# A change to a kernel

A Trainium2 kernel in raw Bass. Each change is traced through the code before it is run; then its result is given, and at the end why.

## The inputs

From the reference program:

~~~python
kernel_name = 'mk_sandwich_d1_jaxref_r8_5a1ea3'
~~~

The reference program's inputs, by name, type and shape:

~~~text
L0_attn_x: float32 [8, 512, 128]
L0_attn_ln_gamma: float32 [128]
L0_attn_ln_beta: float32 [128]
L0_attn_w_qkv: float32 [128, 3072]
L0_attn_w_out: float32 [1024, 128]
L0_ffn_centroids: float32 [8, 128]
L0_ffn_ln_g: float32 [8, 128]
L0_ffn_ln_b: float32 [8, 128]
L0_ffn_w1: float32 [8, 512, 128]
L0_ffn_b1: float32 [8, 512]
L0_ffn_w2: float32 [8, 128, 512]
L0_ffn_b2: float32 [8, 128]
~~~

## The kernel

This version passes the check below. Parts that the changes do not touch are left out, as marked.

~~~python
from contextlib import ExitStack
import numpy as np
import concourse.bass as bass
from concourse import mybir
F32 = mybir.dt.float32
F32R = mybir.dt.float32r
I32 = mybir.dt.int32
U32 = mybir.dt.uint32
ALU = mybir.AluOpType
ACT = mybir.ActivationFunctionType
AX = mybir.AxisListType
B, N, D = 8, 512, 128
H, DH = 16, 64
E, F = 8, 512
P = 128
EPS = 1e-5
SCALE = DH ** -0.5
NP = H // 2
PAIRS = B * NP
KT = N // P
TILES = B * KT
HALF = DH // 2
WC = 2 * P
FC = F // P
AHEAD = 5
BEHIND = 5
RING = 2 * KT
SLOTS = TILES + E - 1
CAP = B * N + P
ROWS = E * CAP + P
XH, XS, X1, ALPHA, REST, TOKEN, ROW = 0, D, 2 * D, 3 * D, 3 * D + 1, 3 * D + 2, 3 * D + 4
NO_TOKEN = 1 << 20
def sandwich_program(nc, x, wqk, wv, wo, rope, gb, cent_t, eg, eb, w1t, b1, w2t, b2, out):
    rows = nc.dram_tensor("rows", (ROWS, ROW), F32, kind="Internal").ap()
    den_row = nc.dram_tensor("den_row", (2, N), F32, kind="Internal").ap()
    rden_row = nc.dram_tensor("rden_row", (2, N), F32, kind="Internal").ap()
    ctx = ExitStack()
    with ctx:
        def sem(name):
            return ctx.enter_context(nc.semaphore(name))
        def keep(name, shape, dt=F32):
            return ctx.enter_context(nc.sbuf_tensor(name, shape, dt))
# ... lines 43 to 71 left out
        def at(name, shape, dt=F32):
            return attn.enter_context(nc.sbuf_tensor(name, shape, dt))
# ... lines 74 to 105 left out
        def ff(name, shape, dt=F32):
            return ffn.enter_context(nc.sbuf_tensor(name, shape, dt))
# ... lines 108 to 117 left out
        NB = 4
# ... lines 119 to 129 left out
        bank = [ctx.enter_context(nc.psum_tensor(f"bank{i}", [P, 512], F32)) for i in range(4)]
        st_ps = ctx.enter_context(nc.psum_tensor("st_ps", [P, 2, N], F32))
        mx_ps = ctx.enter_context(nc.psum_tensor("mx_ps", [P, 2, N], F32))
# ... lines 133 to 153 left out
        xt_in = sem("xt_in")
        wo_in = [sem("wo_in0"), sem("wo_in1")]
        qk_proj = sem("qk_proj")
# ... lines 157 to 195 left out
        q_route = sem("q_route")
        q_scat = sem("q_scat")
# ... lines 198 to 222 left out
        Q_STEPS = 15
        F_STEPS = 3
        def ge(eng, s, v):
            if isinstance(v, int) and v <= 0:
                return
            eng.wait_ge(s, v)
        def pairs(eng, body):
            body(0, True, False)
            body(1, True, False)
            with eng.Fori(2, BEHIND) as m:
                body(m, True, False)
            body(BEHIND, True, True)
            with eng.Fori(BEHIND + 1, TILES - AHEAD) as m:
                body(m, True, True)
            with eng.Fori(TILES - AHEAD, TILES - 2) as m:
                body(m, False, True)
            body(TILES - 2, False, True)
            body(TILES - 1, False, True)
        def m_is(m, value):
            return isinstance(m, int) and m == value
        def batch(m):
            return m // KT
        def slots(eng, step):
            def one(t, u):
                step(t, u % NB, lambda d: not isinstance(t, int) or 0 <= t + d < SLOTS)
# ... lines 248 to 255 left out
        def turn(t, u):
            return t // NB if isinstance(t, int) else (t - u) // NB
# ... lines 258 to 261 left out
        def _(sp):
            def load_x(T):
                ge(sp, p_v, 4 * T - 2)
                src = x_t[T] if isinstance(T, int) else x_t[bass.ds(T, 1)].rearrange("o p d -> p (o d)")
                sp.dma_start(xraw[:, :], src).then_inc(x_in, 16)
# ... lines 267 to 271 left out
            for T in range(1, AHEAD):
                load_x(T)
            def stage_qk(j, r, p):
                ge(sp, qk_proj, 2 * j - 2)
                sp.dma_start(wqk_st[:, r, :].bitcast(F32), wqk_all[:, p, :].bitcast(F32)).then_inc(qk_in[r], 16)
            def stage_v(j, r, p):
                ge(sp, v_proj, j - 1)
                sp.dma_start(wv_st[:, r, :], wv[p]).then_inc(wv_in[r], 16)
            def stage_out(j, r, p):
                ge(sp, out_mm, j - 1)
                sp.dma_start(wo_st[:, r, :], wo[p]).then_inc(wo_in[r], 16)
            def stage_x(m):
                ge(sp, v_proj, 2 * m)
                sp.wait_ge(p_xt, KT * batch(m) + KT)
                sp.dma_start(xt_st[:, :], xt[:, bass.ds(batch(m) % 2 * N, N)]).then_inc(xt_in, 16)
            def swap(j):
                sp.wait_ge(rope_read, 4 * j + 4)
                for q in range(4):
                    to, fr = q * HALF, (q ^ 1) * HALF
                    sp.dma_start(rope_w[to:to + HALF, :, :], rope_s[fr:fr + HALF, :, :]).then_inc(swap_in, 16)
            def den_spread(n):
                sp.wait_ge(den_copied, n + 1)
                for h in range(2):
                    sp.dma_start(den_row[h:h + 1, :], den_sb[h * DH:h * DH + 1, :]).then_inc(den_out, 16)
                sp.wait_ge(den_out, 32 * (n + 1))
                sp.dma_start(den8[:, :], den_row.rearrange("h (p c) -> (h p) c", c=8)).then_inc(den8_in, 16)
            def rden_spread(n):
                ge(sp, o_norm, n)
                sp.wait_ge(den_recip, n + 1)
                sp.dma_start(rden_row.rearrange("h (p c) -> (h p) c", c=8), rden8[:, :]).then_inc(rden_out, 16)
                sp.wait_ge(rden_out, 16 * (n + 1))
                for h in range(2):
                    sp.dma_start(rden[h * DH:(h + 1) * DH, :], rden_row[h:h + 1, :].to_broadcast([DH, N])).then_inc(rden_in, 16)
            def load_q(Q):
                ge(sp, q_scat, 16 * Q)
                sp.dma_start(pay[:, 0, X1:X1 + D], x_t[bass.ds(Q, 1)].rearrange("o p d -> p (o d)")).then_inc(q_in, 16)
            def body(m, prep, post):
                first = isinstance(m, int) and m == 0
                last = isinstance(m, int) and m == TILES - 1
                half = NP // 2
                for r in range(2):
                    n = 2 * m + r
                    if not r and prep:
                        load_x(m + AHEAD)
                    if not r and post:
                        load_q(m - BEHIND)
                    if not last:
                        swap(n + 2)
                    if not (first and not r):
                        den_spread(n - 1)
                    if r and not last:
                        stage_x(m + 1)
                    if not (isinstance(m, int) and m >= TILES - 2):
                        stage_qk(n + 4, r, (m + 2) % half * 2 + r)
                    if not first:
                        stage_out(n - 1, 1 - r, (m + r - 1) % half * 2 + 1 - r)
                    if not (last or m_is(m, TILES - 2) and r):
                        stage_v(n + 3, 1 - r, (m + 1 + r) % half * 2 + 1 - r)
                    if not (first and not r):
                        rden_spread(n - 1)
            for n in (0, 1):
                sp.wait_ge(s_whi, n + 1)
                sp.wait_ge(s_wlo, n + 1)
                stage_qk(n, n, n)
            stage_x(0)
            for n in (0, 1):
                stage_v(n, n, n)
                stage_out(n, n, n)
            swap(0)
            for n in (2, 3):
                sp.wait_ge(s_whi, NP)
                sp.wait_ge(s_wlo, NP)
                stage_qk(n, n - 2, n)
                if n == 2:
                    swap(1)
                    stage_v(2, 0, 2)
            sp.dma_start(w1s[:, :, :], w1t.rearrange("e d f -> d e f")).then_inc(s_ew, 16)
            sp.dma_start(w2s[:, :, :, :], w2t.rearrange("e (c p) d -> p e c d", p=P)).then_inc(s_ew, 16)
            sp.dma_start(egb[:, 0, :], eg).then_inc(s_ew, 16)
            sp.dma_start(egb[:, 1, :], eb).then_inc(s_ew, 16)
            sp.dma_start(cts[:, :], cent_t).then_inc(s_ew, 16)
            pairs(sp, body)
            den_spread(PAIRS - 1)
            stage_out(PAIRS - 1, 1, NP - 1)
            sp.wait_ge(q_scat, 16 * (TILES - BEHIND))
            for k in range(BEHIND):
                sp.dma_start(pay[:, k, X1:X1 + D], x_t[TILES - BEHIND + k]).then_inc(q_in, 16)
            rden_spread(PAIRS - 1)
            sp.wait_ge(out_read, PAIRS)
            sp.dma_start(b1s[:, :, :], b1.rearrange("(o e) f -> o e f", o=1).to_broadcast([P, E, F])).then_inc(s_eb, 16)
            sp.dma_start(b2s[:, :, :], b2.rearrange("(o e) f -> o e f", o=1).to_broadcast([P, E, D])).then_inc(s_eb, 16)
            sp.wait_ge(r_p, 2)
            sp.dma_start(rows[E * CAP:ROWS, :], fill[:, :]).then_inc(s_dummy, 16)
            sp.wait_ge(s_route, 1)
            sp.wait_ge(q_scat, 16 * TILES)
            sp.wait_ge(s_dummy, 16)
            sp.wait_ge(s_fill, 16 * E)
# ... lines 369 to 383 left out
        def _(pool):
            g = nc.gpsimd
            order = [0]
            def link(ins):
                order[0] += 1
                ins.then_inc(s_gc, 1)
                pool.wait_ge(s_gc, order[0])
            g.memset(ident[:, :], 0.0)
            g.memset(upper[:, :], 1.0)
# ... lines 393 to 411 left out
            def rstd(src, dst, stat, own, done, i):
                pool.wait_ge(stat, i + 1)
                g.tensor_tensor(dst, src, eps[:, :], ALU.add).then_inc(own, 1)
                pool.wait_ge(own, i + 1)
                g.tensor_tensor(dst, dst, minus_half[:, :], ALU.pow).then_inc(done, 1)
            def p_rs(T, i):
                rstd(pst[:, 7:8], prs[:, i:i + 1], p_stat, p_g, p_rstd, 2 * T + i)
            def q_rs(Q, i, k=0):
                rstd(stats[:, k, 7:8], rstd_q[:, k, 0:1], q_stat, q_g, q_rstd, Q * 3 + i)
            def low_x(T):
                pool.wait_ge(p_hi, T + 1)
                at_ = bass.ds(T % RING * P, P)
                g.tensor_tensor(xt_lo[:, at_], xt[:, at_], xt_hi[:, at_].bitcast(F32), ALU.subtract).then_inc(p_lo, 1)
            def low_weights(p):
                pool.wait_ge(s_whi, p + 1)
                g.tensor_tensor(wqk_all[:, p, WC:2 * WC], w_land[:, p, :], wqk_all[:, p, 0:WC].bitcast(F32),
                                ALU.subtract).then_inc(s_wlo, 1)
            for T in range(AHEAD):
                p_rs(T, 0)
                p_rs(T, 1)
                low_x(T)
                if T < 2:
                    low_weights(T)
            for p in range(2, NP):
                low_weights(p)
            def add_rope(j):
                pool.wait_ge(swap_in, 64 * (j + 1))
                ge(pool, hi_done, 6 * j)
                ge(pool, lo_done, 4 * j)
                g.tensor_tensor(roped[:, :, :], rope_c[:, :, :], rope_w[:, :, :], ALU.add).then_inc(rope_added, 1)
            def add_probs(n, r, kt, routed=None):
                if kt == 1:
                    ge(pool, den_mm, n - 1)
                else:
                    pool.wait_ge(pool_sum, 3 * n + kt - 1)
                if routed is not None:
                    pool.wait_ge(q_route, routed)
                pool.wait_ge(exp_done, 8 * n + 2 * kt + 2)
                first = probs[:, r, :, 0, :] if kt == 1 else psums[:, r, :, :]
                g.tensor_tensor(psums[:, r, :, :], first, probs[:, r, :, kt, :], ALU.add).then_inc(pool_sum, 1)
            def normalise(n, r):
                pool.wait_ge(rden_in, 32 * (n + 1))
                pool.wait_ge(o_copied, n + 1)
                ge(pool, out_mm, n)
                g.tensor_tensor(onorm[:, :], osb[:, r, :], rden[:, :], ALU.mult).then_inc(o_norm, 1)
            def scatter(k=0):
                g.indirect_dma_start(out=rows, out_offset=bass.IndirectOffsetOnAxis(ap=pos[:, k:k + 1], axis=0),
                                     in_=pay[:, k, :], in_offset=None).then_inc(q_scat, 16)
            def body(m, prep, post):
                first = isinstance(m, int) and m == 0
                last = isinstance(m, int) and m == TILES - 1
                T, Q = m + AHEAD, m - BEHIND
                for r in range(2):
                    n = 2 * m + r
                    if not r and prep:
                        p_rs(T, 0)
                    if not r and post:
                        q_rs(Q, 0)
                    if not first:
                        normalise(n - 2, r)
                    add_probs(n, r, 1)
                    if not r and post:
                        q_rs(Q, 1)
                    if not r and prep:
                        p_rs(T, 1)
                    if not last:
                        add_rope(n + 2)
                    add_probs(n, r, 2)
                    if r and prep:
                        low_x(T)
                    if not r and post:
                        q_rs(Q, 2)
                    add_probs(n, r, 3, Q + 1 if r and post else None)
                    if r and post:
                        scatter()
            add_rope(0)
            add_rope(1)
            pairs(pool, body)
            normalise(PAIRS - 2, 0)
            normalise(PAIRS - 1, 1)
            for i in range(3):
                for k in range(BEHIND):
                    pool.wait_ge(q_stat, 3 * (TILES - BEHIND) + i * BEHIND + k + 1)
                    g.tensor_tensor(rstd_q[:, k, 0:1], stats[:, k, 7:8], eps[:, :], ALU.add).then_inc(q_g, 1)
                    pool.wait_ge(q_g, 3 * (TILES - BEHIND) + i * BEHIND + k + 1)
                    g.tensor_tensor(rstd_q[:, k, 0:1], rstd_q[:, k, 0:1], minus_half[:, :], ALU.pow).then_inc(q_rstd, 1)
            for k in range(BEHIND):
                pool.wait_ge(q_route, TILES - BEHIND + k + 1)
                scatter(k)
            pool.wait_ge(out_read, PAIRS)
            g.memset(fill[:, :], 0.0).then_inc(r_p, 1)
            pool.wait_ge(r_p, 1)
            g.memset(fill[:, TOKEN:TOKEN + 1], float(NO_TOKEN)).then_inc(r_p, 1)
            pool.wait_ge(r_p, 2)
            pool.wait_ge(s_route, 1)
            for e in range(E):
                g.indirect_dma_start(out=rows, out_offset=bass.IndirectOffsetOnAxis(ap=fpos[:, e:e + 1], axis=0),
                                     in_=fill[:, :], in_offset=None).then_inc(s_fill, 16)
            def step(t, u, on):
                if on(-3):
                    pool.wait_ge(f_res, t - 2)
                    pool.wait_ge(f_tok, t - 2)
                if on(-1):
                    w = (u - 1) % NB
                    pool.wait_ge(f_stat, t)
                    g.tensor_tensor(frs[:, w, 0:1], fst[:, w, 7:8], eps[:, :], ALU.add).then_inc(f_g, 1)
                    pool.wait_ge(f_g, t)
                    g.tensor_tensor(frs[:, w, 0:1], frs[:, w, 0:1], minus_half[:, :], ALU.pow).then_inc(f_rstd, 1)
                if on(-3):
# ... lines 521 to 524 left out
                if on(-2):
                    w = (u - 2) % NB
                    pool.wait_ge(f_norm, t - 1)
                    g.tensor_tensor(ores[:, w, :], yrow[:, w, :], rest_in[:, w, X1 - XS:X1 - XS + D], ALU.add)\
                     .then_inc(f_res, 1)
            slots(pool, step)
        @block.scalar
        def _(act):
# ... lines 533 to 536 left out
            def high_x(T):
                act.wait_ge(p_xt, T + 1)
                at_ = bass.ds(T % RING * P, P)
                a.activation(xt_hi[:, at_], xt[:, at_], ACT.Copy).then_inc(p_hi, 1)
# ... lines 541 to 546 left out
            def copy_v(j, r):
                act.wait_ge(v_proj, j + 1)
                ge(act, av_done, j - 1)
                a.activation(vals[:, r].rearrange("p k d -> p (k d)"), scr0[:, :], ACT.Copy).then_inc(v_read, 1)
# ... lines 551 to 554 left out
            def copy_den(n):
                act.wait_ge(den_mm, n + 1)
                ge(act, den_out, 32 * n)
                a.activation(den_sb[:, :], aux_ps[:, :], ACT.Copy).then_inc(den_copied, 1)
            def split_q(j, r):
                act.wait_ge(rope_added, j + 1)
                ge(act, st_mm, 8 * (j - 1))
                for h in range(2):
                    src = roped[h * DH:(h + 1) * DH, 0, :]
                    a.activation(qq[0:DH, r, 0, h, :], src, ACT.Copy).then_inc(hi_done, 1)
                    a.activation(qq[DH:P, r, 0, h, :], src, ACT.Copy).then_inc(hi_done, 1)
            def split_k(j, r):
                for h in range(2):
                    half = slice(h * DH, (h + 1) * DH)
                    for c in range(2):
                        ins = a.activation(kk[half, r, c, h, :], roped[half, 1, :], ACT.Copy)
                    ins.then_inc(hi_done, 1)
            def exps(n, r, kt):
                for h in range(2):
                    act.wait_ge(st_mm, 8 * n + 2 * kt + h + 1)
                    if kt == 0 and h == 0:
                        ge(act, av_done, n - 1)
                        ge(act, pool_sum, 3 * (n - 1))
                    a.activation(probs[:, r, h, kt, :], st_ps[:, h, :], ACT.Exp, scale=SCALE).then_inc(exp_done, 1)
            def exp_alpha(Q, k=0):
                act.wait_ge(q_mx, Q + 1)
                a.activation(rt[:, k, 1:2], rt[:, k, 0:1], ACT.Exp, scale=-1.0).then_inc(q_ea, 1)
            def body(m, prep, post):
                first = isinstance(m, int) and m == 0
                last = isinstance(m, int) and m == TILES - 1
                for r in range(2):
                    n = 2 * m + r
                    more = not (last and r)
                    if not (first and not r):
                        copy_o(n - 1, 1 - r)
                    exps(n, r, 0)
                    if not (first and not r):
                        copy_den(n - 1)
                    exps(n, r, 1)
                    if more:
                        copy_v(n + 1, 1 - r)
                    if r and prep:
                        high_x(m + AHEAD)
                    exps(n, r, 2)
                    exps(n, r, 3)
                    if not last:
                        split_q(n + 2, r)
                        split_k(n + 2, r)
                    if r and post:
                        exp_alpha(m - BEHIND)
            split_q(0, 0)
            split_k(0, 0)
            copy_v(0, 0)
            split_q(1, 1)
            split_k(1, 1)
            pairs(act, body)
            copy_o(PAIRS - 1, 1)
            copy_den(PAIRS - 1)
            for k in range(BEHIND):
                exp_alpha(TILES - BEHIND + k, k)
            def step(t, u, on):
                if on(0):
# ... lines 617 to 621 left out
        def _(dve):
            v = nc.vector
            def stat(src, st, own):
                v.bn_stats(st[:, 0:6], src).then_inc(own, 1)
            def aggregate(st, done):
                v.bn_aggr(st[:, 6:8], st[:, 0:6]).then_inc(done, 1)
            def p_first(T):
                dve.wait_ge(x_in, 16 * (T + 1))
                ge(dve, p_rstd, 2 * T)
                stat(xraw[:, :], pst, p_v)
            def p_second(T):
                dve.wait_ge(p_rstd, 2 * T + 1)
                v.tensor_scalar(xn[:, 0, :], xraw[:, :], pst[:, 6:7], prs[:, 0:1], ALU.subtract, ALU.mult).then_inc(p_v, 1)
                dve.wait_ge(p_v, 4 * T + 2)
                stat(xn[:, 0, :], pst, p_v)
            def p_stats(T, i):
                dve.wait_ge(p_v, 4 * T + 1 + 2 * i)
            def p_mean():
                aggregate(pst, p_stat)
            def p_third(T):
                dve.wait_ge(p_rstd, 2 * T + 2)
                ge(dve, p_tr, T)
                v.tensor_scalar(xn[:, 1, :], xn[:, 0, :], pst[:, 6:7], prs[:, 1:2], ALU.subtract, ALU.mult).then_inc(p_v, 1)
            def p_fourth(T, m):
                dve.wait_ge(p_tr, T + 1)
                if m is not None:
                    dve.wait_ge(qk_proj, 4 * m + 4)
                    dve.wait_ge(xt_in, 16 * (m + 1))
                v.tensor_scalar(xt[:, bass.ds(T % RING * P, P)], aux_ps[:, 0:P], gbs[:, 0:1], gbs[:, 1:2],
                                ALU.mult, ALU.add).then_inc(p_xt, 1)
            for r in range(2):
                v.memset(kk[DH:P, r, 1, 0, :].bitcast(F32), 0.0)
                v.memset(kk[0:DH, r, 1, 1, :].bitcast(F32), 0.0).then_inc(s_clear, 1)
            v.memset(acc[:, :, :], 0.0).then_inc(s_clear, 1)
            dve.wait_ge(s_clear, 3)
            for r in range(2):
                v.memset(kk[DH:DH + KT, r, 1, 0, :].bitcast(F32), 1.0)
                v.memset(kk[0:KT, r, 1, 1, :].bitcast(F32), 1.0).then_inc(s_clear, 1)
            dve.wait_ge(s_const, 32)
            dve.wait_ge(s_gconst, 1)
            for T in range(AHEAD):
                p_first(T)
                p_stats(T, 0)
# ... lines 665 to 668 left out
                p_third(T)
                p_fourth(T, None)
            def rope_products(j, t):
                dve.wait_ge(qk_proj, 2 * j + t + 1)
                ge(dve, rope_added, j)
                ge(dve, swap_in, 64 * j)
                ps = (scr0, scr1)[t]
                v.tensor_tensor(rope_s[:, t, :], ps[:, :], cs[:, 1, :], ALU.mult).then_inc(rope_read, 1)
                v.tensor_tensor(rope_c[:, t, :], ps[:, :], cs[:, 0, :], ALU.mult).then_inc(rope_read, 1)
            def lay_max(j, r):
                dve.wait_ge(t_done, j + 1)
                ge(dve, st_mm, 8 * (j - 1))
                for h, half in ((0, slice(DH, P)), (1, slice(0, DH))):
                    v.tensor_tensor(qq[half, r, 1, h, :].rearrange("p (k n) -> p k n", k=KT),
                                    aux_ps[half, 0:P].rearrange("p (o n) -> p o n", o=1).to_broadcast([DH, KT, P]),
                                    cs[half, 2, :].rearrange("p (k n) -> p k n", k=KT), ALU.mult)\
                     .then_inc(mask_done, 1)
            def low_parts(j, r):
                dve.wait_ge(hi_done, 6 * j + 4)
                ge(dve, st_mm, 8 * (j - 1))
                for h in range(2):
                    half = slice(h * DH, (h + 1) * DH)
                    v.tensor_tensor(qq[half, r, 1, h, :], roped[half, 0, :], qq[half, r, 0, h, :].bitcast(F32),
                                    ALU.subtract).then_inc(lo_done, 1)
                dve.wait_ge(hi_done, 6 * j + 6)
                for h in range(2):
                    half = slice(h * DH, (h + 1) * DH)
                    under = slice((1 - h) * DH, (2 - h) * DH)
                    v.tensor_tensor(kk[under, r, 0, h, :], roped[half, 1, :], kk[half, r, 0, h, :].bitcast(F32),
                                    ALU.subtract).then_inc(lo_done, 1)
            def maxima(j, i):
                if i == 0:
                    ge(dve, t_done, j)
                dve.wait_ge(max_mm, 8 * j + i + 1)
                column = i % 2 * DH + i // 2
                v.tensor_reduce(mxp[:, column:column + 1], mx_ps[:, i % 2, :], AX.X, ALU.max).then_inc(max_read, 1)
            def recip(n):
                dve.wait_ge(den8_in, 16 * (n + 1))
                ge(dve, rden_out, 16 * n)
                v.reciprocal(rden8[:, :], den8[:, :]).then_inc(den_recip, 1)
            def add_out(n, b):
                dve.wait_ge(out_mm, n + 1)
                ge(dve, out_read, n)
                here = acc[:, :, :].rearrange("p t d -> p (t d)")[:, bass.ds(b % 2 * N, N)]
                v.tensor_tensor(here, here, scr1[:, :], ALU.add).then_inc(out_read, 1)
            def q_tile(Q, k, at_, num):
# ... lines 715 to 718 left out
                def mine(i, ins):
                    ins.then_inc(q_v, 1)
                    dve.wait_ge(q_v, at_(i))
                def stats_of(i):
                    dve.wait_ge(q_v, at_((1, 5, 6)[i]))
                def mean():
                    aggregate(st, q_stat)
                def a0(added):
                    dve.wait_ge(out_read, added)
                    ge(dve, q_scat, 16 * Q if k == 0 else 16 * (TILES - BEHIND))
                    stat(here, st, q_v)
                def a1():
                    dve.wait_ge(q_rstd, num(0) + 1)
                    mine(2, v.tensor_scalar(tm, here, st[:, 6:7], rs, ALU.subtract, ALU.mult))
                    dve.wait_ge(q_in, 16 * (Q + 1) if k == 0 and not isinstance(Q, int) or k == 0 and Q < TILES - BEHIND else 16 * TILES)
                    v.tensor_tensor(xa, xa, tm, ALU.add).then_inc(q_v, 1)
                    v.tensor_copy(here, nothing[:, :]).then_inc(q_v, 1)
                    dve.wait_ge(q_v, at_(4))
                    stat(xa, st, q_v)
                def a2():
                    dve.wait_ge(q_rstd, num(1) + 1)
                    ge(dve, q_xst, Q if k == 0 else 0)
                    v.tensor_scalar(xb, xa, st[:, 6:7], rs, ALU.subtract, ALU.mult).then_inc(q_xs, 1)
                    dve.wait_ge(q_xs, Q + 1)
                    stat(xb, st, q_v)
# ... lines 744 to 746 left out
                def copy_xs(transposed):
                    dve.wait_ge(q_xst, transposed)
                    v.tensor_copy(xst[:, k, :], aux_ps[:, 0:P]).then_inc(q_xsc, 1)
                def expert(c, ready):
                    dve.wait_ge(q_aff, ready)
                    af = aux_ps[:, c:c + E]
                    v.tensor_reduce(rt[:, k, 0:1], af, AX.X, ALU.max).then_inc(q_mx, 1)
                    dve.wait_ge(q_mx, Q + 1)
                    mine(8, v.tensor_scalar(ra[:, k, 0, :], af, rt[:, k, 0:1], float(2 * E), ALU.is_lt, ALU.mult))
                    mine(9, v.tensor_tensor(ra[:, k, 0, :], ra[:, k, 0, :], iota8[:, :], ALU.add))
                    mine(10, v.tensor_reduce(rt[:, k, 2:3], ra[:, k, 0, :], AX.X, ALU.min))
                    v.tensor_scalar(oh[:, k, :], iota8[:, :], rt[:, k, 2:3], None, ALU.is_equal).then_inc(q_oh, 1)
                def place(c, ready):
                    dve.wait_ge(q_ea, Q + 1)
                    mine(11, v.tensor_scalar(rt[:, k, 3:4], rt[:, k, 1:2], 1.0, None, ALU.add))
                    mine(12, v.reciprocal(pay[:, k, ALPHA:ALPHA + 1], rt[:, k, 3:4]))
                    v.tensor_scalar(pay[:, k, REST:REST + 1], pay[:, k, ALPHA:ALPHA + 1], -1.0, 1.0, ALU.mult, ALU.add)
                    v.tensor_copy(pay[:, k, TOKEN:TOKEN + 2], token[:, 0:1].to_broadcast([P, 2]))
                    dve.wait_ge(q_rank, ready)
                    mine(13, v.tensor_tensor(ra[:, k, 0, :], base[:, :], aux_ps[:, c:c + E], ALU.add))
                    v.tensor_tensor(base[:, :], base[:, :], aux_ps[:, c + E:c + 2 * E], ALU.add)
                    v.tensor_scalar(token[:, :], token[:, :], float(P), None, ALU.add)
                    mine(14, v.tensor_tensor(ra[:, k, 1, :], ra[:, k, 0, :], oh[:, k, :], ALU.mult))
                    mine(15, v.tensor_reduce(rt[:, k, 4:5], ra[:, k, 1, :], AX.X, ALU.add))
                    v.tensor_copy(pos[:, k:k + 1], rt[:, k, 4:5]).then_inc(q_route, 1)
                return a0, a1, a2, a3, copy_xs, expert, place, stats_of, mean
            def body(m, prep, post):
                first = isinstance(m, int) and m == 0
                last = isinstance(m, int) and m == TILES - 1
                T, Q = m + AHEAD, m - BEHIND
                if post:
                    a0, a1, a2, a3, copy_xs, expert, place, stats_of, mean = q_tile(
                        Q, 0, lambda i: Q * Q_STEPS + i, lambda i: Q * 3 + i)
                n, r = 2 * m, 0
                def both(i, between):
                    if prep and i < 2:
                        p_stats(T, i)
                    if post:
                        stats_of(i)
                    between()
                    if prep and i < 2:
                        p_mean()
                    if post:
                        mean()
                lay_max(n, r)
                if not last:
                    rope_products(n + 2, 0)
                    rope_products(n + 2, 1)
                maxima(n + 1, 0)
                maxima(n + 1, 1)
                if not first:
                    recip(n - 1)
                if prep:
                    p_first(T)
                if post:
                    a0(2 * m - 2)
                both(0, lambda: maxima(n + 1, 2))
                maxima(n + 1, 3)
                if post:
                    a1()
                if prep:
                    p_second(T)
                both(1, lambda: maxima(n + 1, 4))
                maxima(n + 1, 5)
                if post:
                    a2()
                if prep:
                    p_third(T)
                both(2, lambda: maxima(n + 1, 6))
                if not first:
                    add_out(n - 2, batch(m - 1))
                maxima(n + 1, 7)
                if not last:
                    low_parts(n + 2, r)
                if post:
                    a3()
                n, r = 2 * m + 1, 1
                lay_max(n, r)
                if not last:
                    rope_products(n + 2, 0)
                    rope_products(n + 2, 1)
                    maxima(n + 1, 0)
                    maxima(n + 1, 1)
                recip(n - 1)
                if prep:
                    p_fourth(T, m)
                if not last:
                    maxima(n + 1, 2)
                if post:
                    copy_xs(Q + 1)
                if not last:
                    maxima(n + 1, 3)
                    maxima(n + 1, 4)
                if post:
                    expert(0, Q + 1)
                if not last:
                    maxima(n + 1, 5)
                if not first:
                    add_out(n - 2, batch(m - 1))
                if not last:
                    maxima(n + 1, 6)
                if post:
                    place(0, Q + 1)
                if not last:
                    maxima(n + 1, 7)
                    low_parts(n + 2, r)
            rope_products(0, 0)
            rope_products(0, 1)
            low_parts(0, 0)
            rope_products(1, 0)
            rope_products(1, 1)
            for i in range(2 * KT):
                maxima(0, i)
            low_parts(1, 1)
            pairs(dve, body)
            recip(PAIRS - 1)
            add_out(PAIRS - 2, B - 1)
            add_out(PAIRS - 1, B - 1)
            done = TILES - BEHIND
            tiles = [q_tile(done + k, k, lambda i, k=k: done * Q_STEPS + AT[i][k], lambda i, k=k: done * 3 + i * BEHIND + k)
                     for k in range(BEHIND)]
            AT, count = {}, 0
            for part_ in ((1,), (2, 3, 4, 5), (6,), (7,), (8, 9, 10), (11, 12, 13, 14, 15)):
                for k in range(BEHIND):
# ... lines 871 to 873 left out
            for i in range(3):
                for t in tiles:
                    t[i](PAIRS) if i == 0 else t[i]()
                for t in tiles:
                    t[7](i)
# ... lines 879 to 892 left out
            def over(ap, n):
                return ap.rearrange("p (e o) -> p e o", o=1).to_broadcast([P, ap.shape[-1], n])
            def under(ap, n):
                return ap.rearrange("p (o e) -> p o e", o=1).to_broadcast([P, n, ap.shape[-1]])
            dve.wait_ge(q_route, TILES)
            link(v.tensor_tensor(ex[:, 0, :], base[:, :], first_row[:, :], ALU.subtract))
            link(v.tensor_tensor(cmp[:, :, :], over(ex[:, 0, :], TILES), under(iota128[:, :], E), ALU.is_gt))
# ... lines 900 to 922 left out
            v.tensor_copy(tdest[:, :], sl[:, 3, :])
            v.tensor_scalar(fpos[:, :], base[:, :], part[:, 0:1], None, ALU.add).then_inc(s_route, 1)
            dve.wait_ge(s_route, 1)
            dve.wait_ge(s_eb, 32)
            def which(t):
                return dve.value_load(texp[0:1, bass.ds(t, 1)], min_val=0, max_val=E - 1)
# ... lines 929 to 977 left out
        def _(pe):
            t_ = nc.tensor
            def p_turn(T):
                pe.wait_ge(p_v, 4 * T + 4)
                t_.transpose(aux_ps[:, 0:P], xn[:, 1, :], ident[:, :]).then_inc(p_tr, 1)
# ... lines 983 to 989 left out
            def project(r, b, kind):
# ... lines 991 to 994 left out
                t_.matmul(ps[:, :], qk_cols(r, 0, kind), xt_hi[:, cols], start=False, stop=True)\
                  .then_inc(qk_proj, 1)
            def project_q(j, half, r, b):
                pe.wait_ge(qk_in[r], 16 * (half + 1))
                pe.wait_ge(p_lo, KT * b + KT)
                ge(pe, v_read, j - 1)
                ge(pe, rope_read, 4 * j - 2)
                project(r, b, 0)
            def project_k(j, r, b):
                ge(pe, out_read, j - 4)
                ge(pe, rope_read, 4 * j)
                project(r, b, 1)
            def project_v(j, half, r, reads, staged):
                pe.wait_ge(rope_read, reads)
                ge(pe, v_read, j)
                pe.wait_ge(wv_in[r], 16 * (half + 1))
                pe.wait_ge(xt_in, 16 * staged)
                for k in range(KT):
                    ins = t_.matmul(scr0[:, k * P:(k + 1) * P], xt_st[:, k * P:(k + 1) * P], wv_st[:, r, :],
                                    start=True, stop=True)
                ins.then_inc(v_proj, 1)
            def max_scores(j, r, i):
                if i == 0:
                    pe.wait_ge(hi_done, 6 * j + 6)
                    pe.wait_ge(lo_done, 4 * j + 4)
                ge(pe, max_read, 8 * j + i - 1)
                qt, h = i // 2, 1 - i % 2
                t_.matmul(mx_ps[:, i % 2, :], qq[:, r, 0, h, qt * P:(qt + 1) * P], kk[:, r, 0, h, :],
                          start=True, stop=True).then_inc(max_mm, 1)
            def turn_max(j):
                pe.wait_ge(max_read, 8 * j + 8)
                ge(pe, den_copied, j - 1)
                t_.transpose(aux_ps[:, 0:P], mxp[:, :], ident[:, :]).then_inc(t_done, 1)
            def scores(n, r, kt):
                if kt == 0:
                    pe.wait_ge(mask_done, 2 * n + 2)
                for h in range(2):
                    ge(pe, exp_done, 8 * n + 2 * kt + h - 1)
                    ks = slice(kt * P, (kt + 1) * P)
                    t_.matmul(st_ps[:, h, :], kk[:, r, 0, h, ks], qq[:, r, 0, h, :], start=True, stop=False)
                    t_.matmul(st_ps[:, h, :], kk[:, r, 1, h, ks], qq[:, r, 1, h, :], start=False, stop=True)\
                      .then_inc(st_mm, 1)
            def weigh(n, r, kt):
                if kt == 0:
                    pe.wait_ge(v_read, n + 1)
                    ge(pe, o_copied, n)
                pe.wait_ge(exp_done, 8 * n + 2 * kt + 2)
                for h in range(2):
                    ins = t_.matmul(o_ps[h * DH:(h + 1) * DH, :], vals[:, r, kt, h * DH:(h + 1) * DH],
                                    probs[:, r, h, kt, :], start=(kt == 0), stop=(kt == KT - 1))
                if kt == KT - 1:
                    ins.then_inc(av_done, 1)
            def denominators(n, r, laid):
                pe.wait_ge(mask_done, laid)
                pe.wait_ge(pool_sum, 3 * n + 3)
                for h in range(2):
                    ins = t_.matmul(aux_ps[h * DH:(h + 1) * DH, :], ones[:, 0:DH], psums[:, r, h, :], start=True, stop=True)
                ins.then_inc(den_mm, 1)
            def project_out(n, half, r, reads):
                pe.wait_ge(o_norm, n + 1)
                pe.wait_ge(wo_in[r], 16 * (half + 1))
                pe.wait_ge(rope_read, reads)
                ge(pe, out_read, n)
                for k in range(KT):
                    ins = t_.matmul(scr1[:, k * P:(k + 1) * P], onorm[:, k * P:(k + 1) * P], wo_st[:, r, :],
                                    start=True, stop=True)
                ins.then_inc(out_mm, 1)
            def q_turn(Q, k=0):
                pe.wait_ge(q_xs, Q + 1)
                t_.transpose(aux_ps[:, 0:P], pay[:, k, XS:XS + D], ident[:, :]).then_inc(q_xst, 1)
            def q_affinity(Q, k=0, c=0):
                pe.wait_ge(q_xsc, Q + 1)
                t_.matmul(aux_ps[:, c:c + E], xst[:, k, :], cts[:, :], start=True, stop=True).then_inc(q_aff, 1)
            def q_ranks(Q):
                pe.wait_ge(q_oh, Q + 1)
                t_.matmul(aux_ps[:, 0:E], upper[:, :], oh[:, 0, :], start=True, stop=True)
                t_.matmul(aux_ps[:, E:2 * E], ones[:, :], oh[:, 0, :], start=True, stop=True).then_inc(q_rank, 1)
            def body(m, prep, post):
                first = isinstance(m, int) and m == 0
                last = isinstance(m, int) and m == TILES - 1
                T, Q = m + AHEAD, m - BEHIND
                for r in range(2):
                    n = 2 * m + r
                    more = not (last and r)
                    def maxi(*which_):
                        if more:
                            for i in which_:
                                max_scores(n + 1, 1 - r, i)
                    if not r and not first:
                        if post and not m_is(m, BEHIND):
                            pe.wait_ge(q_route, Q)
                        pe.wait_ge(p_xt, T if prep else TILES)
                    turn_max(n)
                    if not last:
                        project_q(n + 2, m + 1, r, batch(m + 1))
                        project_k(n + 2, r, batch(m + 1))
                    maxi(0, 1)
                    scores(n, r, 0)
                    if not (first and not r):
                        denominators(n - 1, 1 - r, 2 * n + 2)
                    maxi(2)
                    scores(n, r, 1)
                    if r and prep:
                        pe.wait_ge(den_copied, n)
                        p_turn(T)
                    weigh(n, r, 0)
                    maxi(3)
                    if r and post:
                        pe.wait_ge(den_copied, n)
                        if prep:
                            pe.wait_ge(p_xt, T + 1)
                        q_turn(Q)
                    if more:
                        project_v(n + 1, m + r, 1 - r, PAIRS * 4 if last else 4 * n + 10, m + r + 1)
                    scores(n, r, 2)
                    weigh(n, r, 1)
                    maxi(4)
                    if r and post:
                        q_affinity(Q)
                    scores(n, r, 3)
                    weigh(n, r, 2)
                    maxi(5)
                    if not first:
                        project_out(n - 2, m - 1, r, PAIRS * 4 if last else 4 * n + 12)
                    maxi(6)
                    weigh(n, r, 3)
                    if r and post:
                        q_ranks(Q)
                    maxi(7)
            dve_ready = 5
            pe.wait_ge(s_clear, dve_ready)
            project_q(0, 0, 0, 0)
            project_k(0, 0, 0)
            project_q(1, 0, 1, 0)
            project_k(1, 1, 0)
            project_v(0, 0, 0, 6, 1)
            for i in range(2 * KT):
                max_scores(0, 0, i)
            pairs(pe, body)
            end = PAIRS - 1
            pe.wait_ge(q_route, TILES - BEHIND)
            denominators(end, 1, 2 * PAIRS)
            project_out(end - 1, TILES - 1, 0, 4 * PAIRS)
            project_out(end, TILES - 1, 1, 4 * PAIRS)
            pe.wait_ge(den_copied, PAIRS)
            done = TILES - BEHIND
            for k in range(BEHIND):
                ge(pe, q_xsc, done + k)
# ... lines 1143 to 1153 left out
            def which(t):
                return pe.value_load(texp[0:1, bass.ds(t, 1)], min_val=0, max_val=E - 1)
# ... lines 1156 to 1182 left out
def rope_constants():
# ... lines 1184 to 1188 left out
    tables[0] = np.tile(cos, (4, 1))
# ... lines 1190 to 1194 left out
def kernel(L0_attn_x, L0_attn_ln_gamma, L0_attn_ln_beta, L0_attn_w_qkv, L0_attn_w_out, L0_ffn_centroids,
# ... lines 1196 to 1216 left out
    args = [nc.dram_tensor(k, a.shape, mybir.dt.from_np(a.dtype), kind="ExternalInput").ap() for k, a in arrays.items()]
    args.append(nc.dram_tensor("out", (B, N, D), F32, kind="ExternalOutput").ap())
# ... lines 1219 to 1221 left out
~~~

## The check

Each version is built for the chip and then run in the instruction-level simulator with its race detector on. The run must end, and the outputs must be finite and agree with the reference within bounds. A version can fail by a data race, a semaphore race, a deadlock, NaN or inf, wrong values, a read of memory that it has not written, or a refusal by the build. The simulator fills memory that was never written with NaN and refuses most reads of bytes that still belong to an earlier tile.

## Change 1, to the kernel above

~~~diff
--- before.py
+++ after.py
@@ -22,7 +22,7 @@
 HALF = DH // 2
 WC = 2 * P
 FC = F // P
-AHEAD = 5
+AHEAD = 6
 BEHIND = 5
 RING = 2 * KT
 SLOTS = TILES + E - 1
@@ -313,22 +313,22 @@
                     n = 2 * m + r
                     if not r and prep:
                         load_x(m + AHEAD)
+                    if not m_is(m, TILES - 2) and not last:
+                        stage_qk(n + 4, r, (m + 2) % half * 2 + r)
+                    if r and not last:
+                        stage_x(m + 1)
+                    if not (first and not r):
+                        den_spread(n - 1)
                     if not r and post:
                         load_q(m - BEHIND)
-                    if not last:
-                        swap(n + 2)
-                    if not (first and not r):
-                        den_spread(n - 1)
-                    if r and not last:
-                        stage_x(m + 1)
-                    if not (isinstance(m, int) and m >= TILES - 2):
-                        stage_qk(n + 4, r, (m + 2) % half * 2 + r)
+                    if not (last or m_is(m, TILES - 2) and r):
+                        stage_v(n + 3, 1 - r, (m + 1 + r) % half * 2 + 1 - r)
                     if not first:
                         stage_out(n - 1, 1 - r, (m + r - 1) % half * 2 + 1 - r)
-                    if not (last or m_is(m, TILES - 2) and r):
-                        stage_v(n + 3, 1 - r, (m + 1 + r) % half * 2 + 1 - r)
                     if not (first and not r):
                         rden_spread(n - 1)
+                    if not (last or m_is(m, TILES - 2) and r):
+                        swap(n + 3)
             for n in (0, 1):
                 sp.wait_ge(s_whi, n + 1)
                 sp.wait_ge(s_wlo, n + 1)
@@ -345,6 +345,7 @@
                 if n == 2:
                     swap(1)
                     stage_v(2, 0, 2)
+            swap(2)
             sp.dma_start(w1s[:, :, :], w1t.rearrange("e d f -> d e f")).then_inc(s_ew, 16)
             sp.dma_start(w2s[:, :, :, :], w2t.rearrange("e (c p) d -> p e c d", p=P)).then_inc(s_ew, 16)
             sp.dma_start(egb[:, 0, :], eg).then_inc(s_ew, 16)
@@ -439,13 +440,11 @@
                 ge(pool, hi_done, 6 * j)
                 ge(pool, lo_done, 4 * j)
                 g.tensor_tensor(roped[:, :, :], rope_c[:, :, :], rope_w[:, :, :], ALU.add).then_inc(rope_added, 1)
-            def add_probs(n, r, kt, routed=None):
+            def add_probs(n, r, kt):
                 if kt == 1:
                     ge(pool, den_mm, n - 1)
                 else:
                     pool.wait_ge(pool_sum, 3 * n + kt - 1)
-                if routed is not None:
-                    pool.wait_ge(q_route, routed)
                 pool.wait_ge(exp_done, 8 * n + 2 * kt + 2)
                 first = probs[:, r, :, 0, :] if kt == 1 else psums[:, r, :, :]
                 g.tensor_tensor(psums[:, r, :, :], first, probs[:, r, :, kt, :], ALU.add).then_inc(pool_sum, 1)
@@ -463,30 +462,38 @@
                 T, Q = m + AHEAD, m - BEHIND
                 for r in range(2):
                     n = 2 * m + r
+                    if not first:
+                        normalise(n - 2, r)
+                    scattered = not r and post and not m_is(m, BEHIND)
+                    if scattered:
+                        pool.wait_ge(q_route, Q)
+                    if not last:
+                        add_rope(n + 2)
+                    elif scattered:
+                        add_probs(n, r, 1)
+                    if scattered:
+                        scatter()
                     if not r and prep:
                         p_rs(T, 0)
                     if not r and post:
                         q_rs(Q, 0)
-                    if not first:
-                        normalise(n - 2, r)
-                    add_probs(n, r, 1)
+                    if not (last and scattered):
+                        add_probs(n, r, 1)
                     if not r and post:
                         q_rs(Q, 1)
                     if not r and prep:
                         p_rs(T, 1)
-                    if not last:
-                        add_rope(n + 2)
-                    add_probs(n, r, 2)
                     if r and prep:
                         low_x(T)
+                    add_probs(n, r, 2)
                     if not r and post:
                         q_rs(Q, 2)
-                    add_probs(n, r, 3, Q + 1 if r and post else None)
-                    if r and post:
-                        scatter()
+                    add_probs(n, r, 3)
             add_rope(0)
             add_rope(1)
             pairs(pool, body)
+            pool.wait_ge(q_route, TILES - BEHIND)
+            scatter()
             normalise(PAIRS - 2, 0)
             normalise(PAIRS - 1, 1)
             for i in range(3):
@@ -590,18 +597,18 @@
                     exps(n, r, 0)
                     if not (first and not r):
                         copy_den(n - 1)
-                    exps(n, r, 1)
                     if more:
                         copy_v(n + 1, 1 - r)
+                    exps(n, r, 1)
                     if r and prep:
                         high_x(m + AHEAD)
                     exps(n, r, 2)
                     exps(n, r, 3)
+                    if r and post:
+                        exp_alpha(m - BEHIND)
                     if not last:
                         split_q(n + 2, r)
                         split_k(n + 2, r)
-                    if r and post:
-                        exp_alpha(m - BEHIND)
             split_q(0, 0)
             split_k(0, 0)
             copy_v(0, 0)
@@ -645,8 +652,8 @@
             def p_fourth(T, m):
                 dve.wait_ge(p_tr, T + 1)
                 if m is not None:
-                    dve.wait_ge(qk_proj, 4 * m + 4)
-                    dve.wait_ge(xt_in, 16 * (m + 1))
+                    dve.wait_ge(qk_proj, 4 * m + 8)
+                    dve.wait_ge(xt_in, 16 * (m + 2))
                 v.tensor_scalar(xt[:, bass.ds(T % RING * P, P)], aux_ps[:, 0:P], gbs[:, 0:1], gbs[:, 1:2],
                                 ALU.mult, ALU.add).then_inc(p_xt, 1)
             for r in range(2):
@@ -725,7 +732,6 @@
                     aggregate(st, q_stat)
                 def a0(added):
                     dve.wait_ge(out_read, added)
-                    ge(dve, q_scat, 16 * Q if k == 0 else 16 * (TILES - BEHIND))
                     stat(here, st, q_v)
                 def a1():
                     dve.wait_ge(q_rstd, num(0) + 1)
@@ -789,32 +795,33 @@
                     if post:
                         mean()
                 lay_max(n, r)
-                if not last:
-                    rope_products(n + 2, 0)
-                    rope_products(n + 2, 1)
                 maxima(n + 1, 0)
-                maxima(n + 1, 1)
-                if not first:
-                    recip(n - 1)
                 if prep:
                     p_first(T)
                 if post:
                     a0(2 * m - 2)
-                both(0, lambda: maxima(n + 1, 2))
+                both(0, lambda: maxima(n + 1, 1))
+                maxima(n + 1, 2)
+                if not first:
+                    add_out(n - 2, batch(m - 1))
                 maxima(n + 1, 3)
                 if post:
                     a1()
                 if prep:
                     p_second(T)
                 both(1, lambda: maxima(n + 1, 4))
+                if not first:
+                    recip(n - 1)
                 maxima(n + 1, 5)
+                if not last:
+                    rope_products(n + 3, 0)
                 if post:
                     a2()
                 if prep:
                     p_third(T)
                 both(2, lambda: maxima(n + 1, 6))
-                if not first:
-                    add_out(n - 2, batch(m - 1))
+                if not last:
+                    rope_products(n + 3, 1)
                 maxima(n + 1, 7)
                 if not last:
                     low_parts(n + 2, r)
@@ -823,15 +830,14 @@
                 n, r = 2 * m + 1, 1
                 lay_max(n, r)
                 if not last:
-                    rope_products(n + 2, 0)
-                    rope_products(n + 2, 1)
                     maxima(n + 1, 0)
                     maxima(n + 1, 1)
-                recip(n - 1)
                 if prep:
                     p_fourth(T, m)
                 if not last:
                     maxima(n + 1, 2)
+                if not first:
+                    add_out(n - 2, batch(m - 1))
                 if post:
                     copy_xs(Q + 1)
                 if not last:
@@ -839,17 +845,18 @@
                     maxima(n + 1, 4)
                 if post:
                     expert(0, Q + 1)
+                recip(n - 1)
                 if not last:
                     maxima(n + 1, 5)
-                if not first:
-                    add_out(n - 2, batch(m - 1))
-                if not last:
+                    if not m_is(m, TILES - 2):
+                        rope_products(n + 3, 0)
                     maxima(n + 1, 6)
+                    if not m_is(m, TILES - 2):
+                        rope_products(n + 3, 1)
+                    maxima(n + 1, 7)
+                    low_parts(n + 2, r)
                 if post:
                     place(0, Q + 1)
-                if not last:
-                    maxima(n + 1, 7)
-                    low_parts(n + 2, r)
             rope_products(0, 0)
             rope_products(0, 1)
             low_parts(0, 0)
@@ -858,6 +865,8 @@
             for i in range(2 * KT):
                 maxima(0, i)
             low_parts(1, 1)
+            rope_products(2, 0)
+            rope_products(2, 1)
             pairs(dve, body)
             recip(PAIRS - 1)
             add_out(PAIRS - 2, B - 1)
@@ -1085,10 +1094,9 @@
                             pe.wait_ge(q_route, Q)
                         pe.wait_ge(p_xt, T if prep else TILES)
                     turn_max(n)
-                    if not last:
-                        project_q(n + 2, m + 1, r, batch(m + 1))
-                        project_k(n + 2, r, batch(m + 1))
                     maxi(0, 1)
+                    if more:
+                        project_v(n + 1, m + r, 1 - r, PAIRS * 4 if last else 4 * n + 10, m + r + 1)
                     scores(n, r, 0)
                     if not (first and not r):
                         denominators(n - 1, 1 - r, 2 * n + 2)
@@ -1098,29 +1106,32 @@
                         pe.wait_ge(den_copied, n)
                         p_turn(T)
                     weigh(n, r, 0)
+                    if not first:
+                        project_out(n - 2, m - 1, r, PAIRS * 4 if last else 4 * n + 12)
                     maxi(3)
+                    scores(n, r, 2)
                     if r and post:
                         pe.wait_ge(den_copied, n)
                         if prep:
                             pe.wait_ge(p_xt, T + 1)
                         q_turn(Q)
-                    if more:
-                        project_v(n + 1, m + r, 1 - r, PAIRS * 4 if last else 4 * n + 10, m + r + 1)
-                    scores(n, r, 2)
                     weigh(n, r, 1)
                     maxi(4)
+                    scores(n, r, 3)
                     if r and post:
                         q_affinity(Q)
-                    scores(n, r, 3)
                     weigh(n, r, 2)
                     maxi(5)
-                    if not first:
-                        project_out(n - 2, m - 1, r, PAIRS * 4 if last else 4 * n + 12)
+                    later = not (last or m_is(m, TILES - 2) and r)
+                    if later:
+                        project_q(n + 3, m + 1 + r, 1 - r, batch(m + 1 + r))
                     maxi(6)
+                    if later:
+                        project_k(n + 3, 1 - r, batch(m + 1 + r))
                     weigh(n, r, 3)
+                    maxi(7)
                     if r and post:
                         q_ranks(Q)
-                    maxi(7)
             dve_ready = 5
             pe.wait_ge(s_clear, dve_ready)
             project_q(0, 0, 0, 0)
@@ -1130,6 +1141,8 @@
             project_v(0, 0, 0, 6, 1)
             for i in range(2 * KT):
                 max_scores(0, 0, i)
+            project_q(2, 1, 0, 0)
+            project_k(2, 0, 0)
             pairs(pe, body)
             end = PAIRS - 1
             pe.wait_ge(q_route, TILES - BEHIND)
~~~

### Trace

1. The diff in order.
- AHEAD 5 to 6: ring slots of `xt`, `xt_hi` and `xt_lo`, and the loop splits.
- SP: `stage_qk`, `stage_x`, `den_spread` first, `load_q` later, `swap(n + 3)` last; `swap(2)` before the loop.
- Pool: `scatter()` moves to the next tile, `add_rope` goes early, `add_probs` loses its `routed` wait, and a scatter follows the loop.
- ScalarE: `copy_v` and `exp_alpha` go earlier.
- DVE: `p_fourth` bounds rise, `a0` loses `q_scat`, `rope_products(n + 3)` runs one pair further ahead, `add_out`, `recip` and `place` move.
- PE: `project_v` and `project_out` go earlier, `project_q/k(n + 3)` go late, pair 2 is projected before the loop.

2. Does AHEAD = 6 break the tile ranges? The bodies are 0, 1, loop 2..4, 5, loop 6..25, loop 26..29, 30, 31. `prep` covers m = 0..25, so T = 6..31, and the prologue takes 0..5. Every tile appears once.

3. Does T = m+6 overwrite a ring slot still in use? RING is 8, so the old tile is m-2. Its batch ends at half m+1 at the latest. `qk_proj >= 4m+8` means pairs 0..2m+3, hence halves through m+1; `xt_in >= 16(m+2)` means `stage_x` 0..m+1. At m = 2, T = 8 takes slot 0 after qk_proj 16, the eight pairs of batch 0. `high_x` and `low_x` follow through `p_xt` and `p_hi`. The higher bounds close it.

4. Can `p_fourth` starve? qk_proj 4m+8 comes from `project_k(2m+3)` in PE's r = 0 half. `stage_x(m+1)` waits `v_proj 2m+2`, from `project_v(2m+1)` in r = 0. Both come before DVE's r = 1 `p_fourth`. PE's r = 1 `project_v` needs the same stage_x, which SP issues after `stage_qk(n+4)`; that waits qk_proj 2n+6, pair n+2, projected an iteration earlier.

5. Is the input of the late projections present? `project_q(n+3)` at r = 1 has half m+2. For m+2 = 28, m = 26, p_lo must be 32; `low_x(31)` ran at m = 25. For m = 2, p_lo 8 comes from T = 7 at m = 1. The weight ring is 1-r, half m+1+r, and `qk_in` matches: pair 3 waits qk_in[1] 32, pair 4 waits qk_in[0] 48.

6. scr0 (PSUM). The order is q(n+2), v(n+1), q(n+3). `project_v(n+1)` waits rope_read 4n+10, exactly the end of `rope_products(n+2, 0)`; at n = 0 that is 10, reached by the new prologue call. `project_q(n+3)` waits v_read n+2, the copy of V for n+1. Each write follows the last read.

7. scr1. The order is k(n+2), out(n-2), k(n+3). `project_out` waits rope_read 4n+12, pair n+2 complete, with the last tile capped at 256. `project_k(j)` waits out_read j-4 = n-1, produced by `add_out(n-2)`, and rope_read 4j. The unchanged constants fit.

8. Rope chain. `swap(2)` waits rope_read 12; DVE gives that after rope_added 2 and swap_in 128; PE's `project_q(2)` needs v_read 1 and qk_in[0] 32, both from prologue work. In iteration n, `add_rope(n+2)` needs swap_in 64(n+3), issued at the end of SP iteration n-1, and hi_done 6(n+2), lo_done 4(n+2) from iteration n-1. `rope_products(n+3)` then waits rope_added n+3 and SP's swap follows. Last trip: m = 30, r = 0 handles pair 63; r = 1 is excluded on PE, DVE and SP alike. `rope_w` is rewritten only after rope_products(j) waited for add_rope(j-1). Counts agree.

9. Cycle through SP, DVE and Pool? In r = 0, SP's `load_q` waits q_scat 16Q. Pool scatters Q-1 after `normalise(n-2)`, `q_route Q` and `add_rope(n+2)`, all fed by iteration n-1. `den_spread(n-1)` waits ScalarE after `exps(n, 0)`, which needs `scores(n, 0)`. DVE's `a1` waits q_in, then gives `recip(n-1)`, which SP's `rden_spread` needs after load_q. `stage_out(n-1)` waits out_mm n-1; its `project_out(n-2)` needs o_norm n-1 from Pool's start. No edge returns.

10. Tile r = 1: low_x now precedes `add_probs(…, 2)`. It needs high_x, thus p_fourth, thus p_turn, which PE issues before weigh 0. None needs the third probability sum. `exp_alpha` before the splits needs `expert` and q_aff; scores 3 and q_affinity need only exps through kt = 2. `place` after `low_parts` waits q_ea and q_rank, neither dependent on place. It ends before PE reuses `aux_ps`, through `q_route, Q` at the next m.

11. Last tile on Pool: the `elif scattered` branch does add_probs 1 first and the later call is skipped, so pool_sum still rises by 3. The final `scatter()` waits q_route 27 and q_scat totals 16·27 before SP's tail loads. At m = 5 `scattered` is false, so Q = 0 goes out at m = 6. Scatter count is 26 in bodies, 1 after, 5 in the drain: 32.

12. What did the deleted `ge(dve, q_scat, 16 * Q …)` protect? Scatter Q-1 reads `pay[:, 0, :]` and `pos`. The write of `xa` follows `q_in 16(Q+1)`, whose load waited q_scat 16Q; xb, ALPHA, TOKEN and `pos` are later still. `a0` itself writes only `st`. One write precedes q_in: `mine(2, … tm …)`. If `tm` lies in `pay`, nothing printed orders it after the asynchronous scatter: `q_rstd` proves only that Pool went past issuing. The definition of `tm` is in the left-out part of q_tile, so this stays open.

13. Does `add_out` between `a0` and `a1` touch tile Q? Q = m-5 lies in batch (m-5)//4, the add goes to batch (m-1)//4, one further, thus the other half of `acc`. `a0(2m-2)` at m = 5 wants out_read 8, batch 0 complete, supplied by the r = 1 add of m = 4. No overlap.

14. Forecast: all counts traced on printed lines agree, including prologue and last trips, and no deadlock or wrong operand is found. The riskiest access is the earlier write of `tm` after losing the q_scat wait; for the printed `pay` writes, `q_in` closes the order through `load_q`. If it fails, a data race between the scatter and `tm` is met first. The printed lines favour a pass, with that substantial doubt.

Verdict before the run: it passes the check (chance of passing: 57 in 100).

### Result

The version passed the check.

## Why change 1 passed

A near version deadlocked:

~~~text
DeadlockException: Deadlock detected!
simulate(): machine quiescent with 10 timeline(s) still parked — deadlock:
  Core 0: DVE waits for PL, PL waits for DVE.
  The program has branches, so an instruction said to be still to come may never run.
  Core 0: DVE is stuck at I-9785 (FusedRegOps, just before kernel.py:629): q_scat (Sem172) is 0 and must be >= 16. PL I-1835 (DMACopy, kernel.py:459) would add 16, but comes 9 instructions after I-1812, where PL is stuck; 9 more instructions would add to it.
[cut]
~~~

From that version to this one (the hunks that bear on the fault; 3 others are left out):

~~~diff
--- before.py
+++ after.py
@@ -467,14 +465,19 @@
                     if not first:
                         normalise(n - 2, r)
+                    scattered = not r and post and not m_is(m, BEHIND)
+                    if scattered:
+                        pool.wait_ge(q_route, Q)
                     if not last:
                         add_rope(n + 2)
+                    elif scattered:
+                        add_probs(n, r, 1)
+                    if scattered:
+                        scatter()
                     if not r and prep:
                         p_rs(T, 0)
                     if not r and post:
                         q_rs(Q, 0)
-                    scattered = not r and post and not m_is(m, BEHIND)
-                    add_probs(n, r, 1, Q if scattered else None)
-                    if scattered:
-                        scatter()
+                    if not (last and scattered):
+                        add_probs(n, r, 1)
                     if not r and post:
                         q_rs(Q, 1)
@@ -730,5 +733,4 @@
                 def a0(added):
                     dve.wait_ge(out_read, added)
-                    ge(dve, q_scat, 16 * Q if k == 0 else 16 * (TILES - BEHIND))
                     stat(here, st, q_v)
                 def a1():
~~~

The weakest place is the loop that DVE and Pool form around the payload. In the near version `scatter()` for tile Q-1 stood behind `p_rs(T, 0)` and `q_rs(Q, 0)`. Both need statistics that DVE produces only after `a0`, where `p_mean()` and `mean()` sit inside `both(0, …)`. But `a0` first ran `ge(dve, q_scat, 16 * Q …)`. At m = 6, Q = 1, DVE needed q_scat 16 while tile 0's scatter lay behind Pool's statistics wait. The message shows this: q_scat is 0, must be >= 16, and the DMACopy is 9 instructions past I-1812. It does not name Pool's wait; `p_rs(T, 0)` is the likely one, as it comes first.

The passing version issues `scatter()` after `normalise`, `pool.wait_ge(q_route, Q)` and `add_rope`, all fed by earlier work, and before both rstd calls. At the last tile `add_probs(n, r, 1)` stands in the place of `add_rope`; its waits, `den_mm` and `exp_done`, do not need `a0` of that tile. It also drops the wait in `a0`. Whether either edit alone would pass was not run.

Reuse of the payload stays ordered: `load_q` does `ge(sp, q_scat, 16 * Q)`, and `a1` waits q_in 16(Q+1) before it writes `xa`; the other printed payload writes come later. That this wait means landed data rests on the Trainium skill's DMA page: only the full 16 does. The deadlock rule comes from the code and the message.

The trace in hindsight. The outcome was forecast rightly. Step 12 did most, finding `q_in` and `load_q` as the replacement for the deleted wait, but it asked only about a race. Step 9 listed what precedes the scatter without noting that it now comes before `p_rs` and `q_rs`, the point that avoids the cycle.

Step 9 is false in "`stage_out(n-1)` waits out_mm n-1; its `project_out(n-2)`": `ge(sp, out_mm, j - 1)` with j = n-1 gives n-2, supplied by `project_out(n-3)`. No cycle follows from the correction.

The doubt over `tm` in step 12 rested on left-out lines. The simulator reported no race there; that settles nothing about the chip.

To carry over. When a DMA issue is moved later on its queue or a wait on its semaphore is moved or removed, list the waits ahead of it on that queue and check that none needs an engine already waiting for that DMA; then find the wait that still orders the reuse of its source buffer.
